# A change to a kernel

A Trainium2 kernel in raw Bass. Each change is traced through the code before it is run; then its result is given, and at the end why.

## The inputs

From the reference program:

~~~python
kernel_name = 'mk_sandwich_d1_jaxref_r8_afa092'
_drawn_inputs = setup_inputs
def setup_inputs(seed: int=0):
    np.random.seed(seed)
    _w = jnp.asarray
    def _L0_attn_setup():
        import jax, jax.numpy as jnp
        import numpy as np
        B, S, E, H = (4, 512, 128, 16)
        D = E // H
        def _phi(x):
            return jax.nn.elu(x) + 1.0
        key = jax.random.key(seed)
        k1, k2, k3 = jax.random.split(key, 3)
        x = jax.random.normal(k1, (B, S, E), dtype=jnp.float32)
        W_qkv = jax.random.normal(k2, (E, 3 * E), dtype=jnp.float32) * E ** (-0.5)
        b_qkv = jnp.zeros((3 * E,), dtype=jnp.float32)
        W_proj = jax.random.normal(k3, (E, E), dtype=jnp.float32) * E ** (-0.5)
        b_proj = jnp.zeros((E,), dtype=jnp.float32)
        return {'x': x, 'W_qkv': W_qkv, 'b_qkv': b_qkv, 'W_proj': W_proj, 'b_proj': b_proj}
    _L0_attn_in = _L0_attn_setup()
    def _L0_ffn_setup():
        import jax, jax.numpy as jnp
        import numpy as np
        EPS = 1e-05
        LN_EPS = 1e-05
        NUM_EXPERTS = 8
        TOP_K = 2
        HIDDEN = 128
        INTER = 256
        def _swiglu(x, wg, wu, wd):
            return jax.nn.silu(x @ wg) * (x @ wu) @ wd
        key = jax.random.key(seed)
        ks = jax.random.split(key, 10)
        B, S, H, I, E = (8, 512, HIDDEN, INTER, NUM_EXPERTS)
        std_h = 1.0 / np.sqrt(H)
        std_i = 1.0 / np.sqrt(I)
        return {'x': jax.random.normal(ks[0], (B, S, H), dtype=jnp.float32), 'ln_scale': jnp.ones((H,), dtype=jnp.float32), 'ln_bias': jnp.zeros((H,), dtype=jnp.float32), 'gate_w': jax.random.normal(ks[1], (E, H), dtype=jnp.float32) * 0.01, 'Wg': jax.random.normal(ks[2], (E, H, I), dtype=jnp.float32) * std_h, 'Wu': jax.random.normal(ks[3], (E, H, I), dtype=jnp.float32) * std_h, 'Wd': jax.random.normal(ks[4], (E, I, H), dtype=jnp.float32) * std_i, 'sWg': jax.random.normal(ks[5], (H, I), dtype=jnp.float32) * std_h, 'sWu': jax.random.normal(ks[6], (H, I), dtype=jnp.float32) * std_h, 'sWd': jax.random.normal(ks[7], (I, H), dtype=jnp.float32) * std_i}
    _L0_ffn_in = _L0_ffn_setup()
    _d = {'L0_attn_x': _L0_attn_in['x'], 'L0_attn_W_qkv': _L0_attn_in['W_qkv'], 'L0_attn_b_qkv': _L0_attn_in['b_qkv'], 'L0_attn_W_proj': _L0_attn_in['W_proj'], 'L0_attn_b_proj': _L0_attn_in['b_proj'], 'L0_ffn_ln_scale': _L0_ffn_in['ln_scale'], 'L0_ffn_ln_bias': _L0_ffn_in['ln_bias'], 'L0_ffn_gate_w': _L0_ffn_in['gate_w'], 'L0_ffn_Wg': _L0_ffn_in['Wg'], 'L0_ffn_Wu': _L0_ffn_in['Wu'], 'L0_ffn_Wd': _L0_ffn_in['Wd'], 'L0_ffn_sWg': _L0_ffn_in['sWg'], 'L0_ffn_sWu': _L0_ffn_in['sWu'], 'L0_ffn_sWd': _L0_ffn_in['sWd']}
    _x0 = _d['L0_attn_x']
    _d['L0_attn_x'] = jax.random.normal(jax.random.fold_in(jax.random.key(seed), 1), (8, 1024, 128), dtype=_x0.dtype)
    del _x0
    return _d
def setup_inputs(seed=0):
    import zlib
    import numpy as np
    out = dict(_drawn_inputs(seed))
    spreads = {'L0_attn_b_qkv': (0.0, 0.1),
     'L0_attn_b_proj': (0.0, 0.1),
     'L0_ffn_ln_scale': (1.0, 0.2),
     'L0_ffn_ln_bias': (0.0, 0.1)}
    factors = {}
    for name, (base, spread) in spreads.items():
        noise = np.random.default_rng([zlib.crc32(name.encode()), seed]).standard_normal(out[name].shape)
        drawn = base * np.exp(spread * noise) if base else spread * noise
        out[name] = jnp.asarray(drawn.astype(out[name].dtype))
    for name, factor in factors.items():
        out[name] = (out[name] * factor).astype(out[name].dtype)
    return out
~~~

## The kernel

This version passes the check below. Parts that the changes do not touch are left out, as marked.

~~~python
import concourse.bass as bass
from concourse import mybir
from contextlib import ExitStack
P = 128
E = 128
B, S = 8, 1024
NT = S // P
HEADS, D = 16, 8
INTER = 256
IC = INTER // P
NE = 8
TOK = B * S
W = 2 * P
CAP = TOK + W
ROW = E + 16
UNITS = 2 * TOK // W + NE
SLOTS = NE * CAP + NE * W
PADS = 2 * (NE * W + NE * W)
TILES = 2
WSLOTS = 4
XDEEP = 4
SLOTS_C = 4
LANES = 4
C_ADD_AT = (9, 14)
C_GROUPS = ((0, 1, 8), (1, 2, 8), (3, 2, 8), (5, 2, 6), (7, 1, 4))
C_HELD = 2
QU = 8
# ... lines 28 to 34 stand in the diff
J1 = N1 // QU
SEG = 2 * NE
FIRST_DONE = 48
LN_EPS = 1e-5
# ... lines 39 to 41 left out
PHI_AT = (15, 17, 20, 23, 26, 28, 31)
WEIGHTS_AT = (17, 19, 22, 23, 26, 27, 29)
ROUTER_AT = (50, 51, 52, 53, 54, 55, 56, 57, 58, 59, 60, 61, 62, 63, 64, 65, 66)
PRODUCTS_AT = (46, 53, 64, 72)
SLOTS_AT = (67, 68, 69, 70)
RANK_AT = 4
FIRST_XNORM = 4
# ... lines 49 to 69 stand in the diff
C_NORM_AFTER = (66, 67)
PACK_AT = 5
XNT_AT = 6
Q_AT = 6
XN_AT = 5
KEEP = 2 * NT * E + NT
def program(nc, x, w_qkv, b_qkv, w_proj, b_proj, ln_scale, ln_bias, gate_w, wg, wu, wd, swg, swu, swd, out):
    f32, f32r, bf16, i32 = mybir.dt.float32, mybir.dt.float32r, mybir.dt.bfloat16, mybir.dt.int32
    ALU, ACT, AX = mybir.AluOpType, mybir.ActivationFunctionType, mybir.AxisListType
    ds = bass.ds
# ... lines 80 to 82 left out
    slots_dram = nc.dram_tensor("slots_dram", (SLOTS, ROW), f32, kind="Internal").ap()
    routed_dram = nc.dram_tensor("routed_dram", (2 * TOK + PADS, E), f32, kind="Internal").ap()
    routed_v = routed_dram[0:2 * TOK, :].rearrange("(b p t) f -> b p (t f)", b=B, p=P)
    ctx = ExitStack()
    with ctx:
        def sb(name, shape, dt=f32):
            return ctx.enter_context(nc.sbuf_tensor(name, shape, dt))
        def pb(name):
            return ctx.enter_context(nc.psum_tensor(name, [P, 512], f32))
        def sem(name):
            return ctx.enter_context(nc.semaphore(name))
        wqkv = sb("wqkv", [P, 3 * E])
        wgu = [sb("wgu_slots", [P, NE, 2 * INTER]), sb("pair_rows", [P, NE, 2 * INTER])]
# ... lines 96 to 119 left out
        powers = sb("powers", [P, QU])
        lower8 = sb("lower8", [P, NE, NE])
        unit_no = sb("unit_no", [P, UNITS])
# ... lines 123 to 129 stand in the diff
        xnT = sb("xnT", [P, S])
        q_e = sb("q_e", [P, 2, 512])
        k_e = sb("k_e", [P, 2, 2, E])
        pqT = sb("pqT", [P, S])
        pk = sb("pk", [P, NT, E])
        v1 = sb("v1", [P, NT, ROW])
        kvm = sb("kvm", [P, E + HEADS])
        att = sb("att", [P, NT, E])
# ... lines 138 to 170 left out
        slot_f = sb("slot_f", [P, 2 * NT])
        act_s = sb("act_s", [P, 2, 512])
        hid_s = sb("hid_s", [P, 2, 2, 512])
# ... lines 174 to 180 stand in the diff
        yw = sb("yw", [P, 2 * YB, NT])
        cnt = sb("cnt", [P, NE])
        tl_i = sb("tl_i", [P, SEG], i32)
# ... lines 184 to 199 left out
        pk_sum = sb("pk_sum", [P, UNITS])
        pk_i = sb("pk_i", [P, UNITS], i32)
        unit_row = sb("unit_row", [P, UNITS], i32)
        unit_e = sb("unit_e", [P, 2 + UNITS])
        unit_ei = sb("unit_ei", [P, UNITS], i32)
        own_terms = sb("own_terms", [P, GROUPS, QU])
# ... lines 206 to 209 left out
        unit_ef = sb("unit_ef", [P, UNITS])
# ... lines 211 to 226 left out
        w_in = [sem(f"w_in{i}") for i in range(WSLOTS)]
        spare_in = sem("spare_in")
        setup = sem("setup")
        setup_ps = sem("setup_ps")
        attn_ps, xnT_ps, q_ps, kv_ps, sum_ps = sem("attn_ps"), sem("xnT_ps"), sem("q_ps"), sem("kv_ps"), sem("sum_ps")
# ... lines 232 to 235 left out
        xnT_sb, q_exp, kv_exp, uT_sb, r_done = sem("xnT_sb"), sem("q_exp"), sem("kv_exp"), sem("uT_sb"), sem("r_done")
# ... lines 237 to 245 left out
        dve_passed, pool_passed = sem("dve_passed"), sem("pool_passed")
        att_sb, pq_sb, pk_sb, kvm_sb = sem("att_sb"), sem("pq_sb"), sem("pk_sb"), sem("kvm_sb")
        x1_done = sem("x1_done")
        r_ready, oh_ready, slots_ready, rc_ready = sem("r_ready"), sem("oh_ready"), sem("slots_ready"), sem("rc_ready")
        hid_sb, yi_sb = sem("hid_sb"), sem("yi_sb")
        shid_sb = sem("shid_sb")
        pads_ready, table_ready = sem("pads_ready"), sem("table_ready")
        res_ready = sem("res_ready")
# ... lines 254 to 260 stand in the diff
        pair_sum, pair_read = sem("pair_sum"), sem("pair_read")
        count1 = sem("count1")
        def of(b, n, k=0):
            return b * n + k
        def is_int(b):
            return isinstance(b, int)
        def w_unit(i):
# ... lines 268 to 274 stand in the diff
        def uT_at(b):
            return xnT if is_int(b) and b == B - 1 else uT
        def kept(b, a, z):
            return keep[:, ds(b, 1), a:z].rearrange("p b n -> p (b n)")
        def schedule(step):
            for s in range(B):
                step(s, s % 2)
        def u_bank(k, i):
            return bank_t[1 if is_int(k) and k == B - 1 else 1 - i]
        def x_bank(n):
            return bank_t[0 if n < N1 else n % 2]
        def y_bank(n):
            return bank_h[n % 2]
        def has(b):
            return not is_int(b) or 0 <= b < B
        block = ctx.enter_context(nc.Block())
        @block.sync
        def _(sp):
# ... lines 293 to 307 left out
            for h in range(2):
                e = slice(h * NE // 2, (h + 1) * NE // 2)
                stage = gu_stage[:, h, :].rearrange("p (e n) -> p e n", e=NE // 2)
                sp.dma_start(stage[:, :, 0:INTER], wg[e, :, :].rearrange("e p n -> p e n")).then_inc(ew_loaded, 16)
                sp.dma_start(stage[:, :, INTER:2 * INTER], wu[e, :, :].rearrange("e p n -> p e n")).then_inc(ew_loaded, 16)
# ... lines 313 to 328 left out
            def load_weights(n):
                e = sp.value_load(unit_ei[0:1, n:n + 1], min_val=0, max_val=NE - 1)
                sp.dma_start(w_unit(n), wgu_dram[ds(e, 1), :, :].rearrange("e p n -> p (e n)")).then_inc(w_in[n % WSLOTS], 16)
            def load_unit(n):
                i = n % QU
                row = sp.value_load(unit_row[0:1, n:n + 1], min_val=0, max_val=SLOTS - W)
                sp.dma_start(xb[i // HALF][:, TILES * (i % HALF):TILES * (i % HALF) + TILES, :],
                             slots_dram[ds(row, W), :].rearrange("(p t) n -> p t n", t=TILES)).then_inc(xb_in[i], 16)
            def load_pads():
                sp.wait_ge(pads_ready, 1)
                for e in range(NE):
                    row = sp.value_load(pad_i[0:1, e:e + 1], min_val=0, max_val=NE * CAP - W)
                    sp.dma_start(slots_dram[ds(row, W), :].rearrange("(p t) n -> p (t n)", t=TILES),
                                 pad_rows[:, TILES * e:TILES * e + TILES, :].rearrange("p t n -> p (t n)")).then_inc(pads_in, 16)
# ... lines 343 to 349 left out
            sp.wait_ge(table_ready, 1)
            sp.wait_ge(w_out, 32)
            for n in range(WSLOTS):
                load_weights(n)
            for lane in lane_out:
                sp.wait_ge(lane, 16 * (2 * NT // LANES) * FIRST)
            sp.wait_ge(xnT_ps, 2 * B)
            for n in range(HALF):
                load_unit(n)
            sp.wait_ge(sum_ps, B)
            for n in range(HALF, QU):
                load_unit(n)
            for n in range(UNITS - WSLOTS):
                sp.wait_ge(up_ps, n + 1)
                if n + WSLOTS == N1:
                    sp.wait_ge(table_ready, 2)
# ... lines 366 to 389 stand in the diff
                store(b)
            sp.wait_ge(stored, 16 * B)
        @block.gpsimd
        def _(pool):
# ... lines 394 to 408 left out
            for i in range(2):
                link(g.memset(u_row[i][:, :, E + 4:ROW], 0.0))
# ... lines 411 to 419 left out
            for i in range(QU):
# ... lines 421 to 423 left out
            link(g.iota(unit_no[:, :], [[1, UNITS]], base=0, channel_multiplier=0, allow_small_or_imprecise_dtypes=True))
# ... lines 425 to 433 left out
            link(g.memset(pad_rows[:, :, :], 0.0))
            pool.wait_ge(setup, n[0])
            link(g.iota(spare_rows[:, :, E:E + 1], [[2, TILES * NE], [0, 1]], base=2 * TOK + 2 * NE * W, channel_multiplier=2 * TILES * NE, allow_small_or_imprecise_dtypes=True))
            link(g.iota(pad_rows[:, :, E:E + 1], [[2 * P, TILES * NE], [0, 1]], base=2 * TOK, channel_multiplier=2, allow_small_or_imprecise_dtypes=True))
            pool.wait_ge(setup, n[0])
            pool.sem_inc(spares, 1)
            pool.wait_ge(ew_loaded, 16 * (4 + NE))
            def scatter(k, par):
# ... lines 442 to 452 stand in the diff
                h, k = n // HALF, n % HALF
                if k == 0:
                    pool.wait_ge(yi_sb, h + 1)
# ... lines 456 to 468 stand in the diff
            mm = nc.tensor.matmul
            pe.wait_ge(consts, 1)
            def gate_sums():
                pe.wait_ge(setup_ps, 1)
                mm(bank_h[0][:, 0:NE], ones[:, :], gate_s[:, :], start=True, stop=True)
                mm(bank_h[0][:, NE:2 * NE], ln_bi_w[:, :], gate_t[:, :], start=True, stop=True).then_inc(setup_ps, 1)
            def attn(k, uses):
                pe.wait_ge(kvm_sb, of(k, 1, 1))
                pe.wait_ge(pq_sb, of(k, 2, 2))
                for i in uses:
# ... lines 479 to 482 left out
                    for h in range(2):
                        t = 2 * i + h
                        last = mm(bank_p[i % 2][:, 256 * h:256 * h + E + HEADS], pqT[:, t * P:(t + 1) * P], kvm[:, :], start=True, stop=True)
                    last.then_inc(attn_ps, 1)
            def transpose_xn(f):
                pe.wait_ge(xn_act, of(f, 1, 1))
                for i in range(2):
                    if has(f - 2):
                        if i == 0:
                            pe.wait_ge(uT_sb, of(f, 2, -2))
                        else:
                            pe.wait_ge(rank_read, f - 1)
                    elif has(f - 1):
# ... lines 496 to 509 left out
            def keys_values(f):
# ... lines 511 to 525 left out
                last.then_inc(sum_ps, 1)
            def shared(m, par, stage):
# ... lines 528 to 535 left out
                if stage in (0, 3):
                    pe.wait_ge(uT_sb, of(m, 2, half + 1))
# ... lines 538 to 555 left out
            def transpose_u(k, par, uses):
                for i in uses:
# ... lines 558 to 560 left out
                    if i == 1 and k == B - 1:
                        pe.wait_ge(uT_sb, 2 * k + 1)
# ... lines 563 to 565 left out
            def logits(k):
                for t in range(NT):
                    if t % 4 == 0:
                        pe.wait_ge(uT_sb, of(k, 2, t // 4 + 1))
                    last = mm(bank_t[1][:, t * NE:(t + 1) * NE], uT_at(k)[:, t * P:(t + 1) * P], gate_c[:, :], start=True, stop=True)
                last.then_inc(logit_ps, 1)
            def ranks(m):
                pe.wait_ge(oh_ready, of(m, 1, 1))
                o = bank_t[1]
                if m == FIRST:
                    mm(o[:, 128:128 + NE], ones_bf[:, 0:P], total_bf[:, :], start=True, stop=True)
                oh = oh_bf[:, :, :].rearrange("p t e -> p (t e)")
                mm(o[:, 64:128], tri[:, :], oh, start=True, stop=False)
                for s in range(1, NT):
                    mm(o[:, 64 + s * NE:128], ones_bf[:, 0:P], oh[:, 0:(NT - s) * NE], start=False, stop=False)
                mm(o[:, 64:128], ones_bf[:, 0:P], total_bf[:, :].unsqueeze(1).to_broadcast([P, NT, NE]), start=False, stop=True).then_inc(rank_ps, 1)
            def step(s, par):
                m = s - 1
                if has(s):
                    keys_values(s)
                if has(m):
                    transpose_u(m, 1 - par, range(1))
                if has(s):
                    attn(s, range(2))
                own = has(m) and not late(m)
                for stage in range(STAGES):
                    if own:
                        shared(m, 1 - par, stage)
                    if stage < 2 and has(s):
                        attn(s, range(stage + 2, stage + 3))
# ... lines 596 to 602 stand in the diff
                    if has(s + 1) and stage == Q_AT:
                        queries(s + 1)
            def late_stages():
                for i in range(LATE * STAGES):
                    shared(B - LATE + i // STAGES, (B - LATE + i // STAGES) % 2, i % STAGES)
            def last_batch(n):
                m = B - 1
                if n in T_AT:
                    transpose_u(m, m % 2, [T_AT.index(n)])
# ... lines 612 to 619 stand in the diff
            transpose_xn(0)
            gate_sums()
            pe.wait_ge(w_loaded, 16 * 7)
            pe.wait_ge(sw_loaded, 16 * 3)
            pe.wait_ge(setup_ps, 3)
            queries(0)
            schedule(step)
            pe.wait_ge(table_ready, 1)
# ... lines 628 to 630 left out
            def group_experts():
                at = {i: 3 * (i if i >= 0 else QU + 2 + i) for i in range(-2, QU)}
                number = pe.snap(pack_reg, min_val=0, max_val=(1 << 3 * (QU + 2)) - 1)
                return {i: ((number >> at[i]) & (NE - 1)).with_bounds(min_val=0, max_val=NE - 1) for i in at}
            def transpose_x(x_bank_, i, j):
                k = i % QU
                pe.wait_ge(xb_in[k], (j + i // QU) * 16 + 16)
                for t in range(TILES):
                    last = nc.tensor.transpose(x_bank_[:, t * P:(t + 1) * P], xb[k // HALF][:, TILES * (k % HALF) + t, 0:E], ident[:, :])
                last.then_inc(xbT_ps, 1)
            def gate_up(j, n_, i, first):
                pe.wait_ge(w_in[i % WSLOTS], j * (16 * QU // WSLOTS) + 16 * (i // WSLOTS) + 16)
                for bank, which, done, read in ((bank_g, 0, gate_ps, silu), (bank_p, 1, up_ps, hid_sb)):
# ... lines 644 to 647 left out
                    last.then_inc(done, 1)
            def down(n_, i, e, first):
                if not first:
                    pe.wait_ge(y_sb, TILES * n_ - TILES)
                bank = bank_h[i % 2]
                for t in range(TILES):
# ... lines 654 to 657 left out
            def group(j, one, first, final):
                e = group_experts()
                for i in range(QU):
                    n_ = j * QU + i
                    if one:
                        last_batch(n_)
                    if not (final and i >= QU - X_AHEAD):
                        pe.wait_ge(xbT_sb, n_ + 3 if one else n_ + 2)
                        transpose_x(bank_t[0 if one else (i + X_AHEAD) % 2], i + X_AHEAD, j)
# ... lines 667 to 670 left out
                    if not first or i >= 2:
                        down(n_ - 2, (i - 2) % QU, e[i - 2], first and one and i < 4)
                return e
            def drain(j, e):
                for i in (QU - 2, QU - 1):
                    n_ = j * QU + i
                    pe.wait_ge(hid_sb, n_ + 1)
                    down(n_, i, e[i], False)
# ... lines 679 to 684 stand in the diff
                transpose_x(bank_t[0], n, 0)
            for j in range(J1):
                e = group(j, True, j == 0, j == J1 - 1)
            drain(J1 - 1, e)
            pe.wait_ge(silu, N1)
            pe.wait_ge(y_sb, TILES * N1)
            late_stages()
            pe.wait_ge(table_ready, 2)
            load_pack(J1)
            for n in range(X_AHEAD):
                if n >= 2:
                    pe.wait_ge(xbT_sb, N1 + n - 1)
# ... lines 697 to 704 left out
        def _(act):
# ... lines 706 to 722 left out
            def u_of(k, par):
                act.wait_ge(norm_done, of(k, 1, 3))
                for t in range(NT // 2, NT):
                    ins = A(u_row[par][:, t, 0:E], kept(k, t * E, (t + 1) * E), ACT.Identity, bias=nb_r[par][:, t:t + 1], scale=r_r[par][:, NT + t:NT + t + 1])
# ... lines 727 to 732 left out
            def router_exp(m):
                act.wait_ge(r_ready, of(m, 1, 1))
                A(r_exp[:, :, :], r_in[:, :, :], ACT.Exp).then_inc(r_done, 1)
            def uT_of(k, i):
                act.wait_ge(uT_ps, of(k, 2, i + 1))
                A(uT_at(k)[:, i * 512:(i + 1) * 512], u_bank(k, i)[:, :], ACT.Copy).then_inc(uT_sb, 1)
            def step(s, par):
                if has(s - 2) and not late(s - 2):
                    router_exp(s - 2)
                if has(s):
                    exps(s)
                k = s - 1
                if has(k):
                    u_of(k, 1 - par)
                    uT_of(k, 0)
                own = has(k) and not late(k)
                for stage in range(STAGES):
                    if own:
# ... lines 751 to 758 stand in the diff
                        xnT_of(s + 1)
            def shared(m, par, stage):
                half = 1 if stage in (3, 5, 6) else 0
                k = par * 2 + half
                if stage in (0, 2, 3, 5):
                    c = 1 if stage in (2, 5) else 0
# ... lines 765 to 768 left out
                if stage in (4, 6):
# ... lines 770 to 774 left out
            def last_batch(n):
                m = B - 1
                if n == U_AFTER:
# ... lines 778 to 785 stand in the diff
            xnT_of(0)
            act.wait_ge(setup_ps, 3)
            schedule(step)
            def x_of(n):
                act.wait_ge(xbT_ps, n + 1)
                A(xbT[:, n % XDEEP, :], x_bank(n)[:, 0:W], ACT.Copy).then_inc(xbT_sb, 1)
            def y_of(n):
                h, k = n // HALF, n % HALF
# ... lines 794 to 802 stand in the diff
            def c_norm(g):
                first, batches, act_tiles = C_GROUPS[g]
                act.wait_ge(rc_ready, g + 1)
                for h in range(batches):
                    for t in range(act_tiles):
                        y = kept(first + h, (NT + t) * E, (NT + t + 1) * E)
                        at = slice(h * NT + t, h * NT + t + 1)
                        ins = A(y, y, ACT.Identity, bias=shift[:, g % 2, at], scale=r_c[:, g % 2, at])
                        if t == act_tiles - 1:
                            ins.then_inc(y_normed, 1)
                        yield
            def units(a, z):
                for n in range(a, a + X_AHEAD):
                    x_of(n)
                for n in range(a, z):
# ... lines 818 to 823 left out
                    if n in C_NORM_AFTER:
                        for _ in range(NT // len(C_NORM_AFTER)):
                            next(early_norm)
                y_of(z - 2)
                y_of(z - 1)
            early_norm = c_norm(0)
# ... lines 830 to 832 left out
            act.wait_ge(hid_sb, N1)
# ... lines 834 to 840 left out
        def _(dv):
# ... lines 842 to 888 left out
            def weights_setup():
# ... lines 890 to 892 left out
                v.tensor_scalar(ln_bi_w[:, :], ones[:, :], ln_bi[:, 0:1], None, ALU.mult).then_inc(setup_ps, 1)
# ... lines 894 to 907 left out
                dv.wait_ge(setup_ps, 2)
                v.tensor_copy(gate_b[:, :], bank_h[0][:, NE:2 * NE])
                v.scalar_tensor_tensor(out=gate_c[:, :], in0=bank_h[0][:, 0:NE], scalar=-1.0 / E, in1=gate_s[:, :], op0=ALU.mult, op1=ALU.add).then_inc(setup_ps, 1)
                yield
            def phi(f):
# ... lines 913 to 923 left out
                dv.wait_ge(sum_ps, of(f, 1, 1))
# ... lines 925 to 942 left out
            def attention(f):
                for i in range(4):
                    dv.wait_ge(attn_ps, of(f, 4, i + 1))
# ... lines 946 to 958 left out
            def residual(k, par):
# ... lines 960 to 964 left out
                last.then_inc(x1_done, 1)
                v.scalar_tensor_tensor(out=kept(k, 2 * NT * E, KEEP), in0=mean_a[:, :], scalar=-0.5, in1=r_a[:, :], op0=ALU.mult, op1=ALU.mult)
                yield
                dv.wait_ge(x1_done, of(k, 1, 1))
                dv.sem_inc(dve_passed, 1)
                yield from tile_stats(lambda t: x1[:, t, :], lambda t: st_r[par][:, t, :])
            def x_stats(g, par):
                dv.wait_ge(x_loaded[par], (g - par) * 8 + 16)
                dv.sem_inc(dve_passed, 1)
                yield from tile_stats(lambda t: kept(g, t * E, (t + 1) * E), lambda t: st_r[par][:, NT + t, :])
                yield
            def norms(k, g, par):
# ... lines 977 to 983 left out
                at = slice(a if k is not None else NT + a, NT + z)
# ... lines 985 to 988 left out
                if k is not None and (not is_int(k) or k >= 2):
                    for lane in lane_out:
                        dv.wait_ge(lane, 16 * (2 * NT // LANES) * (k - 1))
                    dv.sem_inc(dve_passed, 1)
                v.scalar_tensor_tensor(out=nb_r[par][:, a:z], in0=mean_r[:, a:z], scalar=-0.5, in1=r_r[par][:, NT + a:NT + z], op0=ALU.mult, op1=ALU.mult).then_inc(norm_done, 1)
                yield
            def u_rows(k, par):
# ... lines 996 to 1000 left out
                dv.sem_inc(dve_passed, 1)
# ... lines 1002 to 1016 left out
            def router(m, par):
# ... lines 1018 to 1068 left out
            def weights(m, par):
                dv.wait_ge(r_done, of(m, 1, 1))
                c = inc(v.tensor_reduce(esum[:, :], r_exp[:, :, 0:NE], AX.X, ALU.add))
                yield
                wait(c)
                c = inc(v.scalar_tensor_tensor(out=den[:, :], in0=esum[:, :], scalar=EPS, in1=r_exp[:, :, NE], op0=ALU.mult, op1=ALU.add))
                yield
                wait(c)
                c = inc(v.tensor_scalar(den[:, :], den[:, :], 1.0, None, ALU.add))
                yield
                wait(c)
                c = inc(v.reciprocal(wden[:, :], den[:, :]))
                yield
                wait(c)
                v.tensor_copy(u_row[par][:, :, E + 2], wden[:, :])
                yield
                v.scalar_tensor_tensor(out=u_row[par][:, :, E + 3], in0=r_exp[:, :, NE], scalar=-1.0, in1=wden[:, :], op0=ALU.add, op1=ALU.mult).then_inc(slots_ready, 1)
                yield
            def slots(m, par):
                dv.wait_ge(rank_ps, of(m, 1, 1))
                wait(total_at[0])
                if m == FIRST:
                    v.tensor_copy(cnt[:, :], bank_t[1][:, 128:128 + NE]).then_inc(count1, 1)
                v.tensor_tensor(pos[:, :, :], bank_t[1][:, 64:128].rearrange("p (t e) -> p t e", e=NE), per_e(region[:, :]), ALU.add).then_inc(rank_read, 1)
                c = inc(v.tensor_tensor(total[:, :], total[:, :], total_new[:, :], ALU.add))
                yield
                wait(c)
                inc(v.tensor_copy(total_bf[:, :], total[:, :]))
                inc(v.tensor_tensor(oh1[:, :, :], oh1[:, :, :], pos[:, :, :], ALU.mult))
                c = inc(v.tensor_tensor(oh2[:, :, :], oh2[:, :, :], pos[:, :, :], ALU.mult))
                yield
                wait(c)
                inc(v.tensor_reduce(slot_f[:, 0:NT], oh1[:, :, :], AX.X, ALU.add))
                c = inc(v.tensor_reduce(slot_f[:, NT:2 * NT], oh2[:, :, :], AX.X, ALU.add))
                yield
                wait(c)
                inc(v.tensor_copy(slot_i[par][:, :], slot_f[:, :]))
                yield
            def main(s, par):
                if has(s - 1):
                    yield from residual(s - 1, 1 - par)
                    yield from norms(s - 1, s + 1 if has(s + 1) else None, 1 - par)
                    yield from u_rows(s - 1, 1 - par)
                if has(s):
                    yield from attention(s)
                    yield from att_norm(s)
# ... lines 1115 to 1119 left out
            def nothing():
                return iter(())
            def numbers(a, z):
                groups, at = slice(a // QU, z // QU), slice(a, z)
# ... lines 1124 to 1138 left out
                before = unit_e[:, at].rearrange("p (g u) -> p g u", u=QU)
# ... lines 1140 to 1146 left out
                v.tensor_tensor(unit_pack[:, groups], own_i[:, groups], before_i[:, groups], ALU.bitwise_or).then_inc(table_ready, 1)
# ... lines 1148 to 1189 left out
            def table2():
# ... lines 1191 to 1226 left out
                c = inc(v.tensor_reduce(pk_sum[:, N1:UNITS], p2, AX.X, ALU.add))
                yield
                wait(c)
                c = inc(v.scalar_tensor_tensor(out=pk_i[:, N1:UNITS], in0=first_row[:, :], scalar=key17[:, 0:1], in1=pk_sum[:, N1:UNITS], op0=ALU.add, op1=ALU.add))
                yield
                wait(c)
                yield from numbers(N1, UNITS)
            def closing(m, tail):
                yield from slots(m, m % 2)
                for _ in tail:
                    yield
# ... lines 1238 to 1243 stand in the diff
                    yield
            def step(s, par):
                side = [(phi(s) if has(s) else nothing(), PHI_AT),
# ... lines 1247 to 1253 stand in the diff
                    for _ in side[0][0]:
                        for _ in range(FIRST_XNORM):
                            next(side[1][0], None)
                for i, _ in enumerate(main(s, par)):
# ... lines 1258 to 1279 stand in the diff
                wait(c)
                c = inc(v.tensor_tensor(yw[:, place, :], other[:, place, :], x_[:, :, E + 3], ALU.mult))
                yield
                wait(c)
                inc(v.tensor_tensor(yi[:, place, :], other[:, place, :], x_[:, :, E], ALU.add))
                c = inc(v.tensor_tensor(yw[:, place, :], yw[:, place, :], x_[:, :, E + 2], ALU.add))
                yield
                wait(c)
                dv.sem_inc(yi_sb, 1)
                yield
            def unit(n):
                if n % HALF == 0:
                    for _ in tails(n // HALF):
                        pass
                hidden(n)
            def c_sums(g):
                first, batches, _ = C_GROUPS[g]
                for b in range(first, first + batches):
                    dv.wait_ge(pair_in[b % SLOTS_C], 16 * (b // SLOTS_C + 1))
                    v.tensor_tensor(pair(b)[:, :, 0, :], pair(b)[:, :, 0, :], pair(b)[:, :, 1, :], ALU.add).then_inc(pair_sum, 1)
                    yield
                    dv.wait_ge(pair_sum, b + 1)
                    shared = kept(b, NT * E, 2 * NT * E).rearrange("p (t n) -> p t n", n=E)
                    v.tensor_tensor(shared, shared, pair(b)[:, :, 0, :], ALU.add).then_inc(pair_read, 1)
                    yield
                    dv.wait_ge(pair_read, b + 1)
                    for t in range(NT):
                        c_last[g % 2] = inc(v.bn_stats(st_of[g % 2][:, (b - first) * NT + t, :], kept(b, (NT + t) * E, (NT + t + 1) * E)))
                        if t % 2:
                            yield
            def c_scale(g):
                first, batches, _ = C_GROUPS[g]
                n_t = batches * NT
                r, z = r_c[:, g % 2, 0:n_t], shift[:, g % 2, 0:n_t]
                yield from moments(st_of[g % 2][:, 0:n_t, :], mean_r[:, 0:n_t], sum_r[:, 0:n_t], gap_r[:, 0:n_t], ve[:, 0:n_t], E * LN_EPS, c_last[g % 2])
                if g >= 2:
                    dv.wait_ge(y_normed, C_GROUPS[g - 1][0])
                yield from rsqrt(r, ve[:, 0:n_t], nt_[:, 0:n_t])
                c = inc(v.scalar_tensor_tensor(out=z, in0=mean_r[:, 0:n_t], scalar=-0.5, in1=r, op0=ALU.mult, op1=ALU.mult))
                yield
                wait(c)
                z = z.rearrange("p (b t) -> p b t", b=batches)
                v.tensor_tensor(z, keep[:, first:first + batches, 2 * NT * E:KEEP], z, ALU.add).then_inc(rc_ready, 1)
                yield
            def c_norm(g):
                first, batches, act_tiles = C_GROUPS[g]
                dv.wait_ge(rc_ready, g + 1)
                for h in range(batches):
                    for t in range(act_tiles, NT):
                        y = kept(first + h, (NT + t) * E, (NT + t + 1) * E)
                        at = slice(h * NT + t, h * NT + t + 1)
                        inc(v.tensor_scalar(y, y, r_c[:, g % 2, at], shift[:, g % 2, at], ALU.mult, ALU.add))
            def c_add(g, k):
                first, batches, _ = C_GROUPS[g]
                for b in range(first, first + batches):
                    wait(k)
                    dv.wait_ge(y_normed, b + 1)
                    v.tensor_tensor(kept(b, 0, NT * E), kept(b, 0, NT * E), kept(b, NT * E, 2 * NT * E), ALU.add).then_inc(res_ready, 1)
                    yield
            st_of = [st_c, st_r[0]]
            c_last = [0, 0]
# ... lines 1341 to 1366 stand in the diff
                unit(n_)
                steps = STRAND
                while pieces and n_ >= pieces[0][0] and steps:
                    steps -= 1
                    if next(pieces[0][1], pieces) is pieces:
                        assert n_ < pieces[0][2]
                        pieces.pop(0)
            assert not pieces
            dv.wait_ge(y_ps, N1)
            for b in range(B - LATE, B):
                for _ in products(b, b % 2):
                    pass
# ... lines 1379 to 1381 left out
            for n_ in range(N1, UNITS):
                unit(n_)
                for _ in range(C_STRAND):
                    if n_ >= C_FROM and not held:
                        held = next(rest)
            for _ in rest:
                pass
_INS = ['L0_attn_x', 'L0_attn_W_qkv', 'L0_attn_b_qkv', 'L0_attn_W_proj', 'L0_attn_b_proj', 'L0_ffn_ln_scale',
        'L0_ffn_ln_bias', 'L0_ffn_gate_w', 'L0_ffn_Wg', 'L0_ffn_Wu', 'L0_ffn_Wd', 'L0_ffn_sWg', 'L0_ffn_sWu', 'L0_ffn_sWd']
def kernel(**inputs):
    import numpy as _np
    import concourse.bacc as _bacc
    from concourse import mybir as _mybir
    from concourse.bass_utils import run_bass_kernel_spmd as _run
    nc = _bacc.Bacc("TRN2", target_bir_lowering=False, num_devices=1)
    arrays, args = {}, []
    for name in _INS:
        a = _np.ascontiguousarray(inputs[name])
        arrays[f"in_{name}"] = a
        args.append(nc.dram_tensor(f"in_{name}", a.shape, _mybir.dt.from_np(a.dtype), kind="ExternalInput").ap())
    args.append(nc.dram_tensor("out_dram", (B, S, E), _mybir.dt.float32, kind="ExternalOutput").ap())
# ... lines 1403 to 1405 left out
~~~

## The check

Each version is built for the chip and then run in the instruction-level simulator with its race detector on. The run must end, and the outputs must be finite and agree with the reference within bounds. A version can fail by a data race, a semaphore race, a deadlock, NaN or inf, wrong values, a read of memory that it has not written, or a refusal by the build. The simulator fills memory that was never written with NaN and refuses most reads of bytes that still belong to an earlier tile.

## Change 1, to the kernel above

~~~diff
--- before.py
+++ after.py
@@ -28,7 +28,7 @@
 GROUPS = UNITS // QU
 HALF = QU // 2
 HALVES = UNITS // HALF
-YB = 3
+YB = 4
 FIRST = 5
 N1 = 32
 N2 = UNITS - N1
@@ -49,21 +49,25 @@
 STAGES = 7
 LATE = 2
 STRAND = 6
-T_AT = (8, 9)
-LOGITS_AT = 10
-ROUTER_FROM = 10
-WEIGHTS_FROM = 13
-RANKS_AT = 14
-SLOTS_FROM = 14
-COUNT_AT = 16
-TABLE_FROM = 16
+SPLIT_STEP = 47
+SEVENTH = B - 2
+RANKS_OF = {5: SEVENTH, 19: B - 1}
+T_AT = (13, 14)
+LOGITS_AT = 15
+COUNT_AT = 21
 X_AHEAD = 3
-U_AFTER = 6
-UT_AFTER = (7, 8)
-EXP_AFTER = 12
-SCATTER_AFTER = 12
-PADS_AFTER = 20
-TABLE1_AT = tuple(range(3, 80, 3))
+SLOTS7_FROM = 5
+MAIN_FROM = 5
+ROUTER_FROM = 15
+WEIGHTS_FROM = 18
+SLOTS_FROM = 19
+TABLE_FROM = 21
+U_AFTER = 12
+UT_AFTER = (13, 14)
+EXP_AFTER = {4: SEVENTH, 17: B - 1}
+SCATTER_AFTER = (4, 16)
+PADS_AFTER = 25
+TABLE1_AT = tuple(range(1, 36, 2))
 C_LOAD_AT = (55, 60)
 C_FROM = 58
 C_STRAND = 3
@@ -123,7 +127,8 @@
         pad_rows = sb("pad_rows", [P, TILES * NE, ROW])
         keep = sb("keep", [P, B, KEEP])
         gu_stage = keep[:, B - 2:B, 0:NE // 2 * 2 * INTER]
-        u_row = [sb(f"u_row{i}", [P, NT, ROW]) for i in range(2)]
+        u_rows_ = sb("u_rows", [P, 2, NT, ROW])
+        u_row = [u_rows_[:, i, :, :] for i in range(2)]
         slot_i = [sb(f"slot_i{i}", [P, 2 * NT], i32) for i in range(2)]
         spare_rows = keep[:, 4:6, :].rearrange("p b n -> p (b n)")[:, 0:TILES * NE * ROW].rearrange("p (e n) -> p e n", n=ROW)
         xn = sb("xn", [P, NT, ROW])
@@ -174,7 +179,8 @@
         act_g = [act_s[:, 0, :], act_s[:, 1, :], q_e[:, 0, :], q_e[:, 1, :]]
         hid = hid_s[:, :, :, :].rearrange("p a c n -> p (a c) n")
         xb = [xn, v1]
-        yb = [pk, att, pqT[:, :].rearrange("p (t n) -> p t n", n=E)]
+        yb = [pk, pqT[:, :].rearrange("p (t n) -> p t n", n=E),
+              wgu[0][:, WSLOTS:WSLOTS + 2, :].rearrange("p e n -> p (e n)").rearrange("p (t n) -> p t n", n=E), att]
         xbT = sb("xbT", [P, XDEEP, W])
         yi = sb("yi", [P, 2 * YB, NT], i32)
         other = sb("other", [P, 2 * YB, NT])
@@ -254,7 +260,7 @@
         lane_out = [sem("lane_out0"), sem("lane_out1"), sem("lane_out2"), sem("lane_out3")]
         pads_in = sem("pads_in")
         xb_in = [sem(f"xb_in{i}") for i in range(QU)]
-        y_out = [sem(f"y_out{i}") for i in range(YB)]
+        y_out = [[sem(f"y_out{i}_{t}") for t in range(TILES)] for i in range(YB)]
         stored = sem("stored")
         minus_set = sem("minus_set")
         pair_in = [sem(f"pair_in{i}") for i in range(SLOTS_C)]
@@ -268,7 +274,7 @@
             return wgu[0][:, i % WSLOTS, :]
         def pair(b):
             places = [wgu[1][:, i * NE // 2:(i + 1) * NE // 2, :].rearrange("p e n -> p (e n)") for i in range(2)]
-            places += [wgu[0][:, NE // 2:NE, :].rearrange("p e n -> p (e n)"), pad_rows[:, :, :].rearrange("p e n -> p (e n)")[:, 0:2 * NT * E]]
+            places += [pad_rows[:, :, :].rearrange("p e n -> p (e n)")[:, 0:2 * NT * E], u_rows_[:, :, :, :].rearrange("p a t n -> p (a t n)")[:, 0:2 * NT * E]]
             return places[b % SLOTS_C].rearrange("p (t c n) -> p t c n", c=2, n=E)
         def late(b):
             return is_int(b) and b >= B - LATE
@@ -366,24 +372,27 @@
                 load_weights(n + WSLOTS)
                 if n == PADS_AFTER:
                     load_pads()
-                if n + QU == N1:
-                    sp.wait_ge(table_ready, 2)
+                if n % HALF == 0:
+                    sp.wait_ge(yi_sb, n // HALF + 1)
+                if n + QU < N1 or N1 <= n < UNITS - QU:
+                    load_unit(n + QU)
+                if n == N1 - 1:
                     sp.wait_ge(pads_in, 16 * NE)
                     for lane in lane_out:
                         sp.wait_ge(lane, 16 * (2 * NT // LANES) * B)
-                if n + QU < UNITS:
-                    if n % HALF == 0:
-                        sp.wait_ge(yi_sb, n // HALF + 1)
-                    load_unit(n + QU)
+                    for i in range(QU):
+                        load_unit(N1 + i)
                 if n == C_LOAD_AT[0]:
-                    for place in range(YB):
-                        sp.wait_ge(y_out[place], 16 * NT * (FIRST_DONE // HALF // YB))
+                    for place in y_out:
+                        for done in place:
+                            sp.wait_ge(done, 16 * HALF * (FIRST_DONE // HALF // YB))
                     for b in range(SLOTS_C):
                         load_pair(b)
                 if n == C_LOAD_AT[1]:
                     load_pair(SLOTS_C)
             for place in range(YB):
-                sp.wait_ge(y_out[place], 16 * NT * (HALVES // YB))
+                for done in y_out[place]:
+                    sp.wait_ge(done, 16 * HALF * len(range(place, HALVES, YB)))
             for b in range(FIRST, B):
                 load_pair(b)
             for b in range(B):
@@ -442,11 +451,16 @@
                 pool.wait_ge(slots_ready, k + 1)
                 for i in range(2 * NT):
                     t, c = divmod(i, 2)
-                    if i % LANES == 0:
-                        if k < B - 1 and (k or i):
-                            for lane in lane_out:
-                                pool.wait_ge(lane, 16 * (k * (2 * NT // LANES) + i // LANES))
-                        pool.sem_inc(pool_passed, 1)
+                    at = k * 2 * NT + i
+                    if k < SEVENTH and i % LANES == 0 and at:
+                        for lane in lane_out:
+                            pool.wait_ge(lane, 16 * (at // LANES))
+                    if k == SEVENTH and i == 0:
+                        for lane in lane_out:
+                            pool.wait_ge(lane, 16 * (at // LANES))
+                    elif k >= SEVENTH and i % 2 == 0:
+                        for one in (at - 3, at - 2):
+                            pool.wait_ge(lane_out[one % LANES], 16 * (one // LANES + 1))
                     g.indirect_dma_start(slots_dram, bass.IndirectOffsetOnAxis(ap=slot_i[par][:, c * NT + t:c * NT + t + 1], axis=0),
                                          u_row[par][:, t, :], None).then_inc(lane_out[i % LANES], 16)
             def scatter_y(n):
@@ -456,13 +470,16 @@
                 for t in range(TILES):
                     pool.wait_ge(y_sb, TILES * n + t + 1)
                     at = TILES * k + t
-                    g.indirect_dma_start(routed_dram, bass.IndirectOffsetOnAxis(ap=yi[:, h % (2 * YB), at:at + 1], axis=0), yb[h % YB][:, at, :], None).then_inc(y_out[h % YB], 16)
-            for k in range(B - 1):
+                    g.indirect_dma_start(routed_dram, bass.IndirectOffsetOnAxis(ap=yi[:, h % (2 * YB), at:at + 1], axis=0), yb[h % YB][:, at, :], None).then_inc(y_out[h % YB][t], 16)
+            for k in range(SEVENTH):
                 scatter(k, k % 2)
-            for n in range(SCATTER_AFTER):
+            for n in range(SCATTER_AFTER[0]):
+                scatter_y(n)
+            scatter(SEVENTH, SEVENTH % 2)
+            for n in range(*SCATTER_AFTER):
                 scatter_y(n)
             scatter(B - 1, (B - 1) % 2)
-            for n in range(SCATTER_AFTER, UNITS):
+            for n in range(SCATTER_AFTER[1], UNITS):
                 scatter_y(n)
         @block.tensor
         def _(pe):
@@ -596,7 +613,7 @@
                     if stage == 1 and has(m):
                         transpose_u(m, 1 - par, range(1, 2))
                         logits(m)
-                    if has(m) and stage == RANK_AT:
+                    if has(m) and stage == RANK_AT and m < SEVENTH:
                         ranks(m)
                     if has(s + 1) and stage == XNT_AT:
                         transpose_xn(s + 1)
@@ -612,8 +629,8 @@
                 if n == LOGITS_AT:
                     pe.wait_ge(uT_sb, 2 * B)
                     logits(m)
-                if n == RANKS_AT:
-                    ranks(m)
+                if n in RANKS_OF:
+                    ranks(RANKS_OF[n])
                 if n == COUNT_AT:
                     pe.wait_ge(oh_ready, B + 1)
                     mm(bank_t[1][:, 128:128 + NE], ones_bf[:, 0:P], total_bf[:, :], start=True, stop=True).then_inc(cnt_ps, 1)
@@ -679,6 +696,7 @@
             load_pack(0)
             pe.wait_ge(sy_sb, 2 * (B - LATE))
             pe.wait_ge(att_sb, 4 * B)
+            pe.wait_ge(uT_sb, 2 * (B - 1))
             for n in range(X_AHEAD):
                 if n:
                     pe.wait_ge(xbT_sb, n)
@@ -751,8 +769,6 @@
                         shared(k, 1 - par, stage)
                     if has(k) and stage == 1:
                         uT_of(k, 1)
-                        if late(k):
-                            router_exp(k)
                     if has(s + 1) and stage == XN_AT:
                         xn_of(s + 1, 1 - par)
                     if has(s + 1) and stage == XNT_AT:
@@ -778,8 +794,8 @@
                     u_of(m, m % 2)
                 if n in UT_AFTER:
                     uT_of(m, UT_AFTER.index(n))
-                if n == EXP_AFTER:
-                    router_exp(m)
+                if n in EXP_AFTER:
+                    router_exp(EXP_AFTER[n])
             act.wait_ge(minus_set, 1)
             A(warm[:, :], minus1[:, 0:1], ACT.Exp)
             xn_of(0, 0)
@@ -794,9 +810,10 @@
                 act.wait_ge(y_ps, n + 1)
                 if k == 0:
                     if h >= YB:
-                        act.wait_ge(y_out[h % YB], 16 * NT * (h // YB))
+                        for done in y_out[h % YB]:
+                            act.wait_ge(done, 16 * HALF * (h // YB))
                     else:
-                        act.wait_ge((sum_ps, x1_done, attn_ps)[h], (B, B, 4 * B)[h])
+                        act.wait_ge((sum_ps, attn_ps, setup_ps, x1_done)[h], (B, 4 * B, 3, B)[h])
                 for t in range(TILES):
                     at = TILES * k + t
                     A(yb[h % YB][:, at, :], y_bank(n)[:, t * E:(t + 1) * E], ACT.Copy, scale=yw[:, h % (2 * YB), at:at + 1]).then_inc(y_sb, 1)
@@ -1238,6 +1255,9 @@
                 dv.wait_ge(slots_ready, B)
                 v.tensor_copy(total_bf[:, :], total[:, :]).then_inc(oh_ready, 1)
                 yield
+            def second_last(m):
+                yield from slots(m, m % 2)
+                yield from weights(m, m % 2)
             def some(strand, count):
                 for _ in range(count):
                     next(strand)
@@ -1247,7 +1267,7 @@
                         (x_first(1, 1) if is_int(s) and s == 0 else x_stats(s + 2, par) if has(s + 2) else nothing(), X_STATS_AT),
                         (weights(s - 2, par) if has(s - 2) and not late(s - 2) else nothing(), WEIGHTS_AT),
                         (router(s - 1, 1 - par) if has(s - 1) else nothing(), ROUTER_AT),
-                        (slots(s - 1, 1 - par) if has(s - 1) else nothing(), SLOTS_AT),
+                        (slots(s - 1, 1 - par) if has(s - 1) and s <= SEVENTH else nothing(), SLOTS_AT),
                         (products(s - 1, 1 - par) if has(s - 1) and not late(s - 1) else nothing(), PRODUCTS_AT),
                         (table1() if s == FIRST + 2 else nothing(), TABLE1_AT)]
                 if is_int(s) and s == 0:
@@ -1258,22 +1278,29 @@
                     for strand, at in side:
                         if i in at:
                             next(strand, None)
-                if has(s - 1) and late(s - 1):
-                    side.append((weights(s - 1, 1 - par), ()))
+                    yield i
+                assert s <= SEVENTH or not any(next(strand, None) for strand, _ in side)
                 for strand, _ in side:
                     for _ in strand:
                         pass
             for strand in (x_first(0, 0), weights_setup()):
                 for _ in strand:
                     pass
-            schedule(step)
+            for s in range(B - 1):
+                for _ in step(s, s % 2):
+                    pass
+            seventh = step(B - 1, (B - 1) % 2)
+            for i in seventh:
+                if i == SPLIT_STEP - 1:
+                    break
             def tails(h):
                 j, half, place = h // 2, h % 2, h % (2 * YB)
                 x_ = xb[half]
                 for k in range(half * HALF, (half + 1) * HALF):
                     dv.wait_ge(xb_in[k], j * 16 + 16)
                 if h >= 2 * YB:
-                    dv.wait_ge(y_out[h % YB], 16 * NT * (h // YB - 1))
+                    for done in y_out[h % YB]:
+                        dv.wait_ge(done, 16 * HALF * (h // YB - 1))
                 own = unit_ef[:, h * HALF:(h + 1) * HALF].unsqueeze(2).to_broadcast([P, HALF, TILES])
                 c = inc(v.tensor_tensor(other[:, place, :].rearrange("p (u t) -> p u t", t=TILES), x_[:, :, E + 1].rearrange("p (u t) -> p u t", t=TILES), own, ALU.not_equal))
                 yield
@@ -1341,26 +1368,43 @@
             last_g = len(C_GROUPS) - 1
             def last_stage():
                 yield from c_sums(0)
-                normed = None
-                for g in range(len(C_GROUPS)):
-                    if g == C_HELD:
-                        yield True
-                    sums = c_sums(g + 1) if g < last_g else iter(())
-                    adds = c_add(g - 1, normed) if g else iter(())
+                for g in range(C_HELD):
+                    sums = c_sums(g + 1)
+                    adds = c_add(g - 1, n[0]) if g else iter(())
                     for i, _ in enumerate(c_scale(g)):
                         next(sums, None)
                         if i in C_ADD_AT:
                             next(adds, None)
                         yield
-                    c_norm(g)
-                    normed = n[0]
                     for strand in (adds, sums):
                         for _ in strand:
                             yield
+                yield True
+                for _ in c_scale(C_HELD):
+                    yield
+                yield from c_add(C_HELD - 1, n[0])
+                sums = c_sums(C_HELD + 1)
+                for _ in range(2):
+                    next(sums)
+                    yield
+                yield from c_add(C_HELD, n[0])
+                yield from sums
+                for g in range(C_HELD + 1, len(C_GROUPS)):
+                    sums = c_sums(g + 1) if g < last_g else iter(())
+                    for _ in c_scale(g):
+                        next(sums, None)
+                        yield
+                    c_norm(g)
+                    normed = n[0]
+                    yield from sums
+                    if g == last_g:
+                        yield from c_add(g - 1, before)
+                    before = normed
                 yield from c_add(last_g, normed)
             m = B - 1
             tail = weights(m, m % 2)
-            pieces = [(0, main(B, B % 2), T_AT[0]), (ROUTER_FROM, router(m, m % 2), RANKS_AT), (WEIGHTS_FROM, some(tail, 5), N1),
+            pieces = [(0, seventh, min(RANKS_OF)), (SLOTS7_FROM, second_last(SEVENTH), T_AT[0]), (MAIN_FROM, main(B, B % 2), T_AT[0]),
+                      (ROUTER_FROM, router(m, m % 2), max(RANKS_OF)), (WEIGHTS_FROM, some(tail, 5), N1),
                       (SLOTS_FROM, closing(m, tail), COUNT_AT), (TABLE_FROM, table2(), PADS_AFTER)]
             dv.wait_ge(sy_ps, 2 * (B - LATE))
             for n_ in range(N1):
~~~

### Trace

1. Hunks in order.
   - YB goes 3→4, unit-loop trigger points move, and `TABLE1_AT` becomes 18 steps.
   - `u_row` becomes two halves of one tensor `u_rows_`.
   - `yb` gets four places; `yb[2]` is `wgu[0]` slots 4 and 5.
   - `y_out` is split by tile parity `t`.
   - Pair place 2 becomes `pad_rows` and place 3 `u_rows_`.
   - SP's `load_unit` order changes.
   - Pool's lane waits are rewritten and the `pool_passed` increment is dropped; scatter(6) moves after unit 3, scatter(7) after unit 15.
   - PE ranks batch 6 at unit 5 and gains a `uT_sb` wait.
   - ACT's `router_exp(6)` moves to unit 4; the first-use waits in `y_of` change.
   - DVE splits step 7 at 47, adds `second_last`, and reorders `last_stage`.

2. `u_row`, shapes. `u_rows_` is [P,2,8,144], and `u_rows_[:, i, :, :]` keeps [P,8,144], which every printed use slices. Flattened it holds 2304 elements; the pair place takes 2048 and splits into 8×2×128. `yb[2]` is 2×512 = 1024 = 8×128. `yi`, `other` and `yw` grow by 64 bytes each, and five semaphores are added; both are small.

3. Who touches `wgu[0]` slots 4 and 5? `w_unit` uses `i % WSLOTS`, so slots 0–3 only. Setup DMAs read the weights out of `gu_stage`, part of `keep`, counted by `w_out`; they do not touch these slots. ACT's first write to `yb[2]` is y_of(8), whose own `setup_ps` ≥ 3 says nothing about that. It also waits `y_ps` ≥ 9, and PE reaches that only after `w_in`, whose DMAs SP issues behind `sp.wait_ge(w_out, 32)`. That chain orders it behind those DMAs too. Any further alias in left-out lines is not visible.

4. Other first uses of `yb`. `pk` needs `sum_ps` 8 and `pqT` needs `attn_ps` 32, their last PE readers. `att` at h=3 (unit 12) needs `x1_done` 8, from residual(7), now in main(B) from unit 5 or 6. The piece must end before unit 13, so DVE issues it before unit 13's `hidden`. ACT reaches y_of(12) about two units after unit 12, so no cycle.

5. `y_out` counts. Each half adds 4 increments of 16 = 64 to each `[place][t]`. Half 4 writes place 0 after ACT waits 16·4·(4//4) = 64; half 16 waits 256. tails(8) reuses row 0 of `yi` and waits 64·(8//4−1) = 64, which is half 0. SP at 55 waits 64·(12//4) = 192, halves 0–11, all 48 units. At the end places 0 and 1 have 5 halves and places 2 and 3 have 4, which `len(range(place, HALVES, YB))` gives. Could later increments fill a wait? Each next half writes its place only after ACT has seen the previous count whole.

6. Pool lanes. For k<6, at=4 waits 16 on every lane and at=92 waits 368. For k=6, i=0, at=96 waits 384 on all. At i=2 the waits are for 95 (lane 3, 384) and 96 (lane 0, 400); at i=4 for 97 and 98, each 400. DMA 100 reuses lane 0 after 96 was waited for, and 101 reuses lane 1 after 97. For k=7, i=0 waits for 109 and 110 at 448. No lane has two DMAs in flight, so the warning of the Trainium skill's DMA page about two transfers sharing a semaphore does not bite. DVE's norms(7) waits 384, met only by batches 0–5, since scatter(6) starts behind all four lanes at 384. SP's 320 and 512 are likewise exact. No printed line waits on `pool_passed`; left-out ones cannot be checked.

7. SP's loads. At n=23 unit 31 is loaded. At n=24..30 nothing is; at n=31 units 32–39 are, after `pads_in` 128 and lanes at 512. The `table_ready` 2 wait stays at n=28, before `load_weights(32)`. xb slots 4–7 held units 28–31: `up_ps` 32 covers PE and `yi_sb` 8 at n=28 covers `tails`. From n=32, `n + QU` runs 40..71. At n=64 the wait is `yi_sb` 17; tails(16) precedes hidden(64) and needs loaded units and `y_out` at 192, which SP has already waited for at n=55.

8. Does lane 512 at n=31 close a cycle? Scatter(7) follows scatter_y(15) and needs `slots_ready` 8, produced before unit 21 by `closing`. ACT's y_of(16) needs only half 0 scattered. It cannot.

9. The split. Steps 0–46 of step 7 run before the units. PE waits `att_sb` 32 and `table_ready` 1 before unit 0, so attention(7) and table1 must end by 46, else DVE sits in unit 0 forever. The assert's `any(next(strand, None) …)` sees None from plain yields, so it does not prove exhaustion. phi's slots end at 31, leaving 15 for attention. Lengths unprinted; nothing shows an overrun.

10. Batch 6 in the units. DVE does 6 steps a unit, so step 66, the last router slot, is the 20th, after unit 3. ACT's `router_exp(6)` after unit 4 and PE's ranks(6) at unit 5 find `r_ready` and `oh_ready` issued. `second_last` runs after unit 5: slots(6) has `rank_ps` 7 and weights(6) has `r_done` 7. It makes 10 yields, so main(B) starts at unit 6. `slots_ready` 7 comes after `slot_i[0]` is written, and norms(6) waited for scatter(4) on lanes at 320.

11. PSUM. Router(6) reads bank_t[1] during units; unit transposes use bank_t[0] while `one` holds. ACT's copy of uT(6) half 1 reads bank_t[0], and the new `pe.wait_ge(uT_sb, 14)` covers it. Ranks(6) writes bank_t[1] only after `oh_ready`, behind the router's reads. transpose_u(7) at unit 13 follows main(B), which DVE issues after slots(6); its exact wait is left out, but its data comes from norms(7), later in that strict FIFO.

12. Batch 7. ACT copies uT after 13 and 14; PE transposes at 13 and 14, and its wait for `uT_sb` 15 at 14 is met by ACT after 13, needing only PE's unit 13. Router, exp, ranks and count shift alike by 5.

13. Pair places. `load_pair(3)` at n=55 writes `u_rows_` after lanes at 512 and `up_ps` 56, past transpose_u at 14. `pad_rows` was drained by `pads_in` 128.

14. `last_stage`. Groups 0–2 have act_tiles 8, so the dropped `c_norm` had an empty loop and a self-wait. Adds run 0, 1, 2, then at g=4 group 3 with `before` set at g=3, then group 4, in store order. c_scale(2) rewrites `r_c[0]` behind `y_normed` 1, c_scale(3) behind 3, c_scale(4) behind 5. c_sums(3) uses `st_of[1]`, free after c_scale(1).

15. Weighing. Every printed count closes. What remains is strand length: table1 or attention past step 46 would hang, and main(B) past its 37 steps would trip an assert. Neither is shown. The riskiest new access is ACT's write of `yb[2]` over `wgu[0]`, in slots 4 and 5, which `w_unit` does not use. A pass is expected.

Verdict before the run: it passes the check (chance of passing: 77 in 100).

### Result

The version passed the check. It also gave the right result on a Trainium2 chip.

## Why change 1 passed

A near version failed with a semaphore race:

~~~text
SemaphoreRace: Pool (I-2820) waits for semaphore $180 y_out0 >= 16, which can be met by Pool (I-2814) (incremented it to 16) and also by Pool (I-2818) (incremented it to 32): on hardware the wait may pass after either.
~~~

From that version to this one (the hunks that bear on the fault; 4 others are left out):

~~~diff
--- before.py
+++ after.py
@@ -261,5 +261,5 @@
         pads_in = sem("pads_in")
         xb_in = [sem(f"xb_in{i}") for i in range(QU)]
-        y_out = [sem(f"y_out{i}") for i in range(YB)]
+        y_out = [[sem(f"y_out{i}_{t}") for t in range(TILES)] for i in range(YB)]
         stored = sem("stored")
         minus_set = sem("minus_set")
@@ -466,11 +468,8 @@
                 if k == 0:
                     pool.wait_ge(yi_sb, h + 1)
-                if n:
-                    b, done = (h, TILES * k) if k else (h - 1, NT)
-                    pool.wait_ge(y_out[b % YB], 16 * (NT * (b // YB) + done - 1))
                 for t in range(TILES):
                     pool.wait_ge(y_sb, TILES * n + t + 1)
                     at = TILES * k + t
-                    g.indirect_dma_start(routed_dram, bass.IndirectOffsetOnAxis(ap=yi[:, h % (2 * YB), at:at + 1], axis=0), yb[h % YB][:, at, :], None).then_inc(y_out[h % YB], 16)
+                    g.indirect_dma_start(routed_dram, bass.IndirectOffsetOnAxis(ap=yi[:, h % (2 * YB), at:at + 1], axis=0), yb[h % YB][:, at, :], None).then_inc(y_out[h % YB][t], 16)
             for k in range(SEVENTH):
                 scatter(k, k % 2)
@@ -812,7 +811,8 @@
                 if k == 0:
                     if h >= YB:
-                        act.wait_ge(y_out[h % YB], 16 * NT * (h // YB))
-                    elif h < 3:
-                        act.wait_ge((sum_ps, x1_done, attn_ps)[h], (B, B, 4 * B)[h])
+                        for done in y_out[h % YB]:
+                            act.wait_ge(done, 16 * HALF * (h // YB))
+                    else:
+                        act.wait_ge((sum_ps, attn_ps, setup_ps, x1_done)[h], (B, 4 * B, 3, B)[h])
                 for t in range(TILES):
                     at = TILES * k + t
~~~

The easiest break was counting scatters that are still in flight.

In the near version `scatter_y` waited on a partial count: at n=1, `16 * (NT * (b // YB) + done - 1)` gives 16·(0+2−1) = 16 on `y_out[0]`. By then unit 0 has issued two scatters that increment it, and nothing orders their completion. The message says just this: Pool I-2820 waits for `y_out0 >= 16`, which I-2814 or I-2818 can meet. They are likely unit 0's t=0 and t=1 scatters.

This version drops that wait and splits the semaphore by `t`. Four scatters per half still share each semaphore, but every printed wait asks for the total of whole halves. ACT's `act.wait_ge(done, 16 * HALF * (h // YB))` asks for 64 at half 4, before it writes that place. Pool cannot issue half 4's scatters until ACT raises `y_sb`, so only half 0's four increments can make the 64.

The rule comes from the message and the Trainium skill's DMA page: a count below everything in flight does not say which transfer landed when nothing orders those transfers. Dropping the partial wait is what the printed lines need; whether whole-half waits on unsplit semaphores would also pass with YB=4 is not run.

The trace in hindsight. The forecast was right. Step 5 decided it: 4·16 = 64 per half on each semaphore, waits of 64, 192 and 256, and "Each next half writes its place only after ACT has seen the previous count whole". Step 6 did the same for the lanes: 384 and 400 at i=2, 448 at batch 7's start.

Step 9 rested on left-out lengths of table1 and attention, steps 3, 4 and 11 partly on unseen lines, and step 15 on main(B)'s 37 steps. The pass settles that no strand overran and no assert tripped. The chip run agreed in its result, which does not prove each order.

To carry over. When DMA scatters that share a semaphore overlap, check that every wait on it asks for the total of a whole set of scatters, and that every later increment is ordered after that wait or after the increments that make up that total, for example because the engine that issues the later scatter has first waited for the total, or for a signal that another engine raises only after it has waited for the total. A wait such as DVE's in `tails(8)` may then ask for 64 after half 4's scatters were issued, because ACT saw half 0's 64 first.
